# Layer-0 input loaded in query-tile order, with a separate load of the residual copy and its semaphore and step tables

A Trainium2 kernel in raw Bass, reviewed for correctness before it was run.

## The reference

~~~python
import numpy as np
import jax
import jax.numpy as jnp
def _softmax(x, axis=-1):
    return jax.nn.softmax(x, axis=axis)
def _gelu(x):
    return jax.nn.gelu(x, approximate=True)
def _silu(x):
    return jax.nn.silu(x)
def _sigmoid(x):
    return jax.nn.sigmoid(x)
def _layernorm(x, axis=-1, eps=1e-05):
    m = jnp.mean(x, axis=axis, keepdims=True)
    v = jnp.var(x, axis=axis, keepdims=True)
    return (x - m) / jnp.sqrt(v + eps)
def _scatter_add(tgt, idx, src, axis=0):
    return tgt.at[idx].add(src)
def _segment_sum(src, seg, n):
    return jax.ops.segment_sum(src, seg, n)
kernel_name = 'mk_conv_seq_d2_conv_nchw256_r2_a24d8c'
def setup_inputs(seed: int=0):
    np.random.seed(seed)
    _w = jnp.asarray
    def _rec_inputs():
        import jax
        import jax.numpy as jnp
        _gk = jax.random.key(seed)
        x = 7.22e-05 + 1 * jax.random.normal(jax.random.fold_in(_gk, 1), (8, 128, 32, 32), jnp.float32)
        return x
    x = _rec_inputs()
    def _L0_conv_setup():
        import jax, jax.numpy as jnp
        import numpy as np
        C = 128
        def _conv1x1(x, w, b):
            return jnp.einsum('oc,bchw->bohw', w, x) + b[None, :, None, None]
        key = jax.random.key(seed)
        ks = jax.random.split(key, 10)
        scale = 1.0 / np.sqrt(C)
        inp = {'x': jax.random.normal(ks[0], (8, C, 32, 32), dtype=jnp.float32), 'theta_w': jax.random.uniform(ks[1], (C, C), jnp.float32, -scale, scale), 'theta_b': jax.random.uniform(ks[2], (C,), jnp.float32, -scale, scale), 'phi_w': jax.random.uniform(ks[3], (C, C), jnp.float32, -scale, scale), 'phi_b': jax.random.uniform(ks[4], (C,), jnp.float32, -scale, scale), 'g_w': jax.random.uniform(ks[5], (C, C), jnp.float32, -scale, scale), 'g_b': jax.random.uniform(ks[6], (C,), jnp.float32, -scale, scale), 'wz_w': jax.random.uniform(ks[7], (C, C), jnp.float32, -scale, scale), 'wz_b': jax.random.uniform(ks[8], (C,), jnp.float32, -scale, scale), 'w': jnp.float32(0.5)}
        return inp
    _L0_conv_all = _L0_conv_setup()
    _L0_conv_in = {k: v for k, v in _L0_conv_all.items() if k in ('theta_w', 'theta_b', 'phi_w', 'phi_b', 'g_w', 'g_b', 'wz_w', 'wz_b', 'w')}
    del _L0_conv_all
    def _L1_conv_setup():
        import jax, jax.numpy as jnp
        import numpy as np
        B, C, H, W = (4, 128, 32, 32)
        CK = C // 8
        key = jax.random.key(seed)
        ks = jax.random.split(key, 9)
        s = 0.02
        return {'x': jax.random.normal(ks[0], (B, C, H, W), dtype=jnp.float32), 'Wq': jax.random.normal(ks[1], (CK, C), dtype=jnp.float32) * s, 'bq': jnp.zeros((CK,), dtype=jnp.float32), 'Wk': jax.random.normal(ks[2], (CK, C), dtype=jnp.float32) * s, 'bk': jnp.zeros((CK,), dtype=jnp.float32), 'Wv': jax.random.normal(ks[3], (C, C), dtype=jnp.float32) * s, 'bv': jnp.zeros((C,), dtype=jnp.float32), 'gamma': jnp.asarray(0.01, dtype=jnp.float32), 'Wf': jax.random.normal(ks[4], (C, 2 * C), dtype=jnp.float32) * s, 'bf': jnp.zeros((C,), dtype=jnp.float32)}
    _L1_conv_all = _L1_conv_setup()
    _L1_conv_in = {k: v for k, v in _L1_conv_all.items() if k in ('Wq', 'bq', 'Wk', 'bk', 'Wv', 'bv', 'gamma', 'Wf', 'bf')}
    del _L1_conv_all
    return {'x': x, 'L0_conv_theta_w': _L0_conv_in['theta_w'], 'L0_conv_theta_b': _L0_conv_in['theta_b'], 'L0_conv_phi_w': _L0_conv_in['phi_w'], 'L0_conv_phi_b': _L0_conv_in['phi_b'], 'L0_conv_g_w': _L0_conv_in['g_w'], 'L0_conv_g_b': _L0_conv_in['g_b'], 'L0_conv_wz_w': _L0_conv_in['wz_w'], 'L0_conv_wz_b': _L0_conv_in['wz_b'], 'L0_conv_w': _L0_conv_in['w'], 'L1_conv_Wq': _L1_conv_in['Wq'], 'L1_conv_bq': _L1_conv_in['bq'], 'L1_conv_Wk': _L1_conv_in['Wk'], 'L1_conv_bk': _L1_conv_in['bk'], 'L1_conv_Wv': _L1_conv_in['Wv'], 'L1_conv_bv': _L1_conv_in['bv'], 'L1_conv_gamma': _L1_conv_in['gamma'], 'L1_conv_Wf': _L1_conv_in['Wf'], 'L1_conv_bf': _L1_conv_in['bf']}
def reference(x, L0_conv_theta_w, L0_conv_theta_b, L0_conv_phi_w, L0_conv_phi_b, L0_conv_g_w, L0_conv_g_b, L0_conv_wz_w, L0_conv_wz_b, L0_conv_w, L1_conv_Wq, L1_conv_bq, L1_conv_Wk, L1_conv_bk, L1_conv_Wv, L1_conv_bv, L1_conv_gamma, L1_conv_Wf, L1_conv_bf):
    import jax
    import jax.numpy as jnp
    def _L0_conv_ref(x, theta_w, theta_b, phi_w, phi_b, g_w, g_b, wz_w, wz_b, w):
        import jax, jax.numpy as jnp
        import numpy as np
        C = 128
        def _conv1x1(x, w, b):
            return jnp.einsum('oc,bchw->bohw', w, x) + b[None, :, None, None]
        B, Ch, H, W = x.shape
        N = H * W
        theta = _conv1x1(x, theta_w, theta_b).reshape(B, Ch, N)
        phi = _conv1x1(x, phi_w, phi_b).reshape(B, Ch, N)
        g = _conv1x1(x, g_w, g_b).reshape(B, Ch, N)
        scores = jnp.einsum('bcn,bcm->bnm', theta, phi)
        attn = jax.nn.softmax(scores, axis=-1)
        y = jnp.einsum('bnm,bcm->bnc', attn, g)
        y = y.reshape(B, Ch, H, W)
        z = (1.0 - w) * x + w * _conv1x1(y, wz_w, wz_b)
        return z
    def _L1_conv_ref(x, Wq, bq, Wk, bk, Wv, bv, gamma, Wf, bf):
        import jax, jax.numpy as jnp
        import numpy as np
        B, C, H, W = (4, 128, 32, 32)
        CK = C // 8
        b, c, h, w = x.shape
        n = h * w
        xf = x.reshape(b, c, n)
        q = jnp.einsum('oc,bcn->bon', Wq, xf) + bq[None, :, None]
        k = jnp.einsum('oc,bcn->bon', Wk, xf) + bk[None, :, None]
        v = jnp.einsum('oc,bcn->bon', Wv, xf) + bv[None, :, None]
        d_k = q.shape[1]
        att = jnp.einsum('bdi,bdj->bij', q, k) / jnp.sqrt(jnp.asarray(d_k, x.dtype))
        att = jax.nn.softmax(att, axis=-1)
        out = jnp.einsum('bcj,bij->bci', v, att).reshape(b, c, h, w)
        out = gamma * out
        cat = jnp.concatenate([out, x], axis=1)
        fused = jnp.einsum('oc,bchw->bohw', Wf, cat) + bf[None, :, None, None]
        return fused
    def _gn(v, G=32, eps=1e-05):
        B_, C_, H_, W_ = v.shape
        g = v.reshape(B_, G, C_ // G, H_, W_)
        m = jnp.mean(g, axis=(2, 3, 4), keepdims=True)
        s = jnp.var(g, axis=(2, 3, 4), keepdims=True)
        return ((g - m) / jnp.sqrt(s + eps)).reshape(v.shape)
    def _ln_c(v, eps=1e-06):
        m = jnp.mean(v, axis=1, keepdims=True)
        s = jnp.var(v, axis=1, keepdims=True)
        return (v - m) / jnp.sqrt(s + eps)
    def _ln_t(v, eps=1e-05):
        m = jnp.mean(v, axis=-1, keepdims=True)
        s = jnp.var(v, axis=-1, keepdims=True)
        return (v - m) / jnp.sqrt(s + eps)
    def _to_tokens(v):
        B_, C_, H_, W_ = v.shape
        return v.reshape(B_, C_, H_ * W_).transpose(0, 2, 1)
    def _from_tokens(t, like):
        B_, C_, H_, W_ = like.shape
        return t.transpose(0, 2, 1).reshape(B_, C_, H_, W_)
    x = _L0_conv_ref(x, L0_conv_theta_w, L0_conv_theta_b, L0_conv_phi_w, L0_conv_phi_b, L0_conv_g_w, L0_conv_g_b, L0_conv_wz_w, L0_conv_wz_b, L0_conv_w)
    x = _L1_conv_ref(x, L1_conv_Wq, L1_conv_bq, L1_conv_Wk, L1_conv_bk, L1_conv_Wv, L1_conv_bv, L1_conv_gamma, L1_conv_Wf, L1_conv_bf)
    return x
_drawn_inputs = setup_inputs
def setup_inputs(seed=0):
    import zlib
    import numpy as np
    out = dict(_drawn_inputs(seed))
    spreads = {'L1_conv_bq': (0.0, 2.0),
     'L1_conv_bk': (0.0, 2.0),
     'L1_conv_bv': (0.0, 2.0),
     'L1_conv_bf': (0.0, 0.1)}
    factors = {'L0_conv_phi_b': 64.0, 'L1_conv_Wq': 64.0, 'L1_conv_Wk': 64.0, 'L1_conv_Wv': 64.0}
    for name, (base, spread) in spreads.items():
        noise = np.random.default_rng([zlib.crc32(name.encode()), seed]).standard_normal(out[name].shape)
        drawn = base * np.exp(spread * noise) if base else spread * noise
        out[name] = jnp.asarray(drawn.astype(out[name].dtype))
    for name, factor in factors.items():
        out[name] = (out[name] * factor).astype(out[name].dtype)
    return out
~~~

## The kernel before

This version passed the check below.

Parts that the change does not touch are left out, as marked.

~~~python
from contextlib import ExitStack
import concourse.bass as bass
from concourse import mybir
B, C, N, CK = 8, 128, 1024, 16
P = 128
HALF = N // 2
TPB = HALF // P
KT = N // P
CPB = 4
ROW = 32
KROWS = 3 * ROW
BLOCKS = []
for _i in range(B + 2):
    if _i < B:
        BLOCKS.append((0, _i, 0))
    _between = [(1, _i - 2, 1)] if 0 <= _i - 2 else []
    _second = [(0, _i, 1)] if _i < B else []
    BLOCKS += _second + _between if _i == B - 1 else _between + _second
    if 0 <= _i - 1 < B:
        BLOCKS.append((1, _i - 1, 0))
UNITS = TPB * len(BLOCKS)
PERIOD = 16
LOOP_FROM, LOOP_TRIPS = 20, 5
LOOP_TO = LOOP_FROM + PERIOD * LOOP_TRIPS
LAST_STEP = UNITS + 5
def block_index(layer, b, h):
    return BLOCKS.index((layer, b, h))
def _schedule():
    at = {k: ([], []) for k in range(LAST_STEP)}
    def put(k, when, *groups):
        at[k][when].extend(groups)
    for n in range(4):
# ... lines 33 to 57 left out
    for i in range(2, B):
# ... lines 59 to 82 left out
        put(k + 15, 1, ("v", i - 1, 3))
    t = LOOP_FROM + PERIOD * (B - 3)
    put(t + 6, 1, ("f", B - 2, 0))
    put(t + 7, 1, ("qk", B - 2, 0))
# ... lines 87 to 100 left out
    put(t + 19, 1, ("r", B - 2, 0))
    for n in range(4):
        put(t + 20 + n, 1, ("v", B - 1, n))
    put(t + 24, 1, ("r", B - 2, 1))
    put(t + 25, 1, ("f", B - 1, 1))
    put(t + 27, 1, ("r", B - 1, 0))
    put(t + 30, 1, ("r", B - 1, 1))
    return at
SCHEDULE = _schedule()
ORDER = {}
for _k in range(LAST_STEP):
    for _g in SCHEDULE[_k][0] + SCHEDULE[_k][1]:
        ORDER[_g] = len(ORDER)
LOOP_GROUPS = sum(len(SCHEDULE[k][0] + SCHEDULE[k][1]) for k in range(LOOP_FROM))
GROUPS_PER_PERIOD = sum(len(SCHEDULE[k][0] + SCHEDULE[k][1]) for k in range(LOOP_FROM, LOOP_FROM + PERIOD))
HURRIED = {0: (6, 6, 7, 7), 1: (10, 10, 11, 11), 30: (126, 126, 127, 127), 31: (128, 128, 130, 131)}
VALUE_STEPS = [HURRIED.get(gb, tuple(TPB * gb + 6 + c for c in range(CPB))) for gb in range(len(BLOCKS))]
SPLIT_V = {k: (b, n // 2) for k in range(LAST_STEP) for kind, b, n in SCHEDULE[k][0] + SCHEDULE[k][1]
           if kind == "v" and n % 2 == 1 and not (n == 1 and LOOP_FROM <= k < LOOP_TO)}
SPLIT_V.update({LOOP_FROM + PERIOD * i + 14: (i + 1, 0) for i in range(LOOP_TRIPS)})
SPLIT_X = {3: 1, 14: 2, **{LOOP_FROM + PERIOD * (i - 2) + 9: i + 1 for i in range(2, B - 1)}}
KEEP_X = {0: 0, 5: 1, **{LOOP_FROM + PERIOD * (i - 2) + 5: i for i in range(2, B)}}
LOAD_X = {0: 1, 6: 2, **{LOOP_FROM + PERIOD * (i - 2) + 7: i + 1 for i in range(2, B - 1)}}
WARM_UP = 9
W_THETA, W_PHI, W_G, W_Z, W_F2, W_F1, W_V, W_Q = range(0, 8 * P, P)
W_K = W_Q + CK
W_COLS = 7 * P + 2 * CK
SPLIT_COLS = 5 * P
def build(nc, x, weights_t, columns, qk_bias, g_bias, gates, out):
    f32, f32r = mybir.dt.float32, mybir.dt.float32r
    ALU, ACT, AX = mybir.AluOpType, mybir.ActivationFunctionType, mybir.AxisListType
    with ExitStack() as ctx:
        def sb(name, shape, dt=f32):
            return ctx.enter_context(nc.sbuf_tensor(name, shape, dt))
        def sem(name):
            return ctx.enter_context(nc.semaphore(name))
        w_all = sb("w_all", [P, W_COLS])
        w_parts = sb("w_parts", [P, 2, SPLIT_COLS], f32r)
        w_hi, w_lo = w_parts[:, 0, :], w_parts[:, 1, :]
        wqk = sb("wqk", [P, 4, ROW])
        wqk_hi = sb("wqk_hi", [P, P], f32r)
        wqk_lo = sb("wqk_lo", [P, P], f32r)
        wv = sb("wv", [P, P])
        wv_parts = sb("wv_parts", [P, 2, P], f32r)
        f_bias = sb("f_bias", [P, 1])
        g_bias_rows = sb("g_bias_rows", [P, P])
        col = sb("col", [P, 5])
        qk_b = sb("qk_b", [P, 2])
        gate = sb("gate", [P, 2])
        keep = sb("keep", [P, 2])
        ident = sb("ident", [P, P])
        ones = sb("ones", [P, P])
        ones_r = sb("ones_r", [P, P], f32r)
        zero = sb("zero", [P, 1])
        warm = sb("warm", [P, 1])
        x_raw = sb("x_raw", [P, N])
        x_hi = sb("x_hi", [P, N], f32r)
        x_lo = sb("x_lo", [P, N], f32r)
        x_keep_0 = sb("x_keep_0", [P, N])
        x_keep = sb("x_keep", [P, N])
        theta_hi = sb("theta_hi", [P, N], f32r)
        theta_lo = sb("theta_lo", [P, N], f32r)
# ... lines 163 to 172 left out
        probs = sb("probs", [P, 2, N])
        pt_hi = sb("pt_hi", [P, 2, KT, HALF], f32r)
        pt_lo = sb("pt_lo", [P, 2, KT, HALF], f32r)
        neg_max = sb("neg_max", [P, 4])
# ... lines 177 to 205 left out
            return {B - 2: (x_hi, x_lo), B - 1: (g_hi, g_lo)}.get(b, (v_hi, v_lo))
        def f_of(b):
            return x_keep_0 if b == B - 2 else f_part
        scores = ctx.enter_context(nc.psum_tensor("scores", [P, 2, N], f32))
        trans = ctx.enter_context(nc.psum_tensor("trans", [P, N], f32))
        accum = ctx.enter_context(nc.psum_tensor("accum", [P, HALF], f32))
        misc = ctx.enter_context(nc.psum_tensor("misc", [P, HALF], f32))
        weights_loaded = sem("weights_loaded")
        rest_loaded = sem("rest_loaded")
        small_loaded = sem("small_loaded")
        x_loaded = sem("x_loaded")
        ident_ready = sem("ident_ready")
        consts_ready = sem("consts_ready")
        zero_ready = sem("zero_ready")
        w_split = sem("w_split")
        rest_split = sem("rest_split")
        wqk_made = sem("wqk_made")
        wqk_split = sem("wqk_split")
        setup_done = sem("setup_done")
        wv_split = sem("wv_split")
        x_split = sem("x_split")
        x_kept = sem("x_kept")
        scores_ready = sem("scores_ready")
        max_ready = sem("max_ready")
        probs_ready = sem("probs_ready")
        trans_ready = sem("trans_ready")
        pt_hi_ready = sem("pt_hi_ready")
        pt_lo_ready = sem("pt_lo_ready")
        pv_done = sem("pv_done")
        accum_drained = sem("accum_drained")
        r_inv_ready = sem("r_inv_ready")
        misc_ready = sem("misc_ready")
        misc_drained = sem("misc_drained")
        qk_hi_ready = sem("qk_hi_ready")
        q_lo_ready = sem("q_lo_ready")
        k_copied = sem("k_copied")
        proj_split = sem("proj_split")
        first_ready = sem("first_ready")
        first_hi = sem("first_hi")
        x_first = [sem("x_first_0"), sem("x_first_1")]
        x_first_hi = sem("x_first_hi")
        r_split = sem("r_split")
        keep_made = sem("keep_made")
# ... lines 249 to 258 left out
        def units(k, it):
            return k + 1 + PERIOD * it
        def banks(k, bank, it):
            return 2 * k + bank + 1 + 2 * PERIOD * it
        def blocks(gb, it):
            return gb + 1 + (PERIOD // TPB) * it
        def chunks(gb, c, it):
            return CPB * gb + c + 1 + PERIOD * it
        def groups(group, it):
            n = ORDER[group]
            if not isinstance(it, int) and n < LOOP_GROUPS:
# ... lines 270 to 278 left out
        def cols(h):
            return slice(h * HALF, (h + 1) * HALF)
        def f(ap):
            return ap.bitcast(f32)
        def steps(engine, emit):
            for k in range(LOOP_FROM):
                emit(k, 0)
            with engine.Fori(0, LOOP_TRIPS) as it:
                for k in range(LOOP_FROM, LOOP_FROM + PERIOD):
                    emit(k, it)
            for k in range(LOOP_TO, LAST_STEP):
# ... lines 290 to 293 left out
        def last_of_slot(gb):
            layer, b, h = BLOCKS[gb]
            return block_index(layer, b - 1, h) if b else gb - PERIOD // TPB
        def last_result(pair):
            return scores[:, 0, pair * HALF:pair * HALF + 2 * P]
        def last_cols(pair):
            return slice(HALF + pair * 2 * P, HALF + (pair + 1) * 2 * P)
        def drained_block(k):
            ended = [gb for gb in range(len(BLOCKS)) if VALUE_STEPS[gb][-1] == k - 1]
            return ended[0] if ended else None
        def quarter_free(engine, kind, b, h, it):
            if kind == "g" and b == 1:
                engine.wait_ge(g_split, halves(0, h, it, 2))
            elif kind == "g" and b > 1:
                engine.wait_ge(v_split, halves(b - 2, h, it, 2))
            elif kind == "v" and b < B - 1:
                engine.wait_ge(g_split, halves(b + 1, h, it, 2))
            elif kind == "v":
                engine.wait_ge(v_split, halves(b - 1, h, it, 2))
        def value_quarter(quarter):
            full = values_full[:, :].rearrange("p (q n c) -> p q n c", q=4, n=2)
            main, cross = (misc[:, :].rearrange("p (n s c) -> p n s c", n=2, s=2)[:, :, s, :] for s in (0, 1))
            return full[:, quarter, :, :], main, cross
        def summed_block(k):
            gb, off = divmod(k - 5, TPB)
            return gb if off == 0 and 0 <= gb < len(BLOCKS) else None
        block = ctx.enter_context(nc.Block())
        @block.sync
        def _(sp):
            for h in range(2):
                sp.dma_start(x_raw[:, cols(h)], x[0, :, cols(h)]).then_inc(x_first[h], 16)
            sp.dma_start(col[:, :], columns).then_inc(small_loaded, 16)
            sp.dma_start(qk_b[:, :], qk_bias).then_inc(small_loaded, 16)
            sp.dma_start(gate[:, :], gates.partition_broadcast(P)).then_inc(small_loaded, 16)
            sp.dma_start(g_bias_rows[:, :], g_bias.partition_broadcast(P)).then_inc(small_loaded, 16)
            sp.dma_start(w_all[:, 2 * P:W_COLS], weights_t[:, 2 * P:W_COLS]).then_inc(rest_loaded, 16)
            def emit(k, it):
                if k in LOAD_X:
                    b = LOAD_X[k]
                    sp.wait_ge(x_kept, b + it)
                    sp.dma_start(x_raw[:, :], x[b + it]).then_inc(x_loaded, 16)
                gb = drained_block(k)
                if gb is not None and BLOCKS[gb][0] == 1:
                    _, b, h = BLOCKS[gb]
                    sp.wait_ge(out_ready, out_count(gb, it))
                    if gb < len(BLOCKS) - 1:
                        sp.dma_start(out[b + it, :, cols(h)], o_sb[:, cols(h)]).then_inc(stored[h], 16)
                    else:
                        sp.dma_start(out[b, :, last_cols(0)], o_sb[:, last_cols(0)]).then_inc(stored[h], 16)
                        sp.wait_ge(out_ready, out_count(gb, it) + 1)
                        sp.dma_start(out[b, :, last_cols(1)], o_sb[:, last_cols(1)]).then_inc(stored[h], 16)
            steps(sp, emit)
            sp.wait_ge(stored[0], 16 * B)
            sp.wait_ge(stored[1], 16 * (B + 1))
        @block.tensor
        def _(pe):
            def three(dst, hi_l, lo_l, hi_r, lo_r):
                nc.tensor.matmul(dst, hi_l, hi_r, start=True, stop=False)
                nc.tensor.matmul(dst, hi_l, lo_r, start=False, stop=False)
                return nc.tensor.matmul(dst, lo_l, hi_r, start=False, stop=True)
            def unit_scores(k, it):
                layer, b, h = BLOCKS[k // TPB]
                t = k % TPB
                if k >= 2:
                    pe.wait_ge(probs_ready, units(k - 2, it))
                if t == 0 and layer == 0:
                    pe.wait_ge(proj_split, projection("phi", b, 0, it))
                if t == 0 and layer == 1:
                    pe.wait_ge(misc_drained, groups(("qk", b, 1), it))
                    pe.wait_ge(q_lo_ready, halves(b, 1, it))
                    pe.wait_ge(k_copied, halves(b, 1, it))
                for half in range(2):
                    if t == 0 and layer == 0 and half == 1:
                        pe.wait_ge(proj_split, projection("phi", b, 1, it))
                    dst = scores[:, k % 2, cols(half)]
                    if layer == 0:
                        queries = slice(TPB * h + t, N, KT)
                        (t_hi, t_lo), (p_hi, p_lo) = theta_of(b), phi_of(b)
                        last = three(dst, t_hi[:, queries], t_lo[:, queries], p_hi[:, cols(half)], p_lo[:, cols(half)])
                    else:
                        q0 = h * HALF + t * P
                        last = nc.tensor.matmul(dst, q_of(b)[0:KROWS, q0:q0 + P], k_of(b)[0:KROWS, cols(half)],
                                                start=True, stop=True)
                last.then_inc(scores_ready, 1)
            def unit_transposes(k, it):
                pe.wait_ge(probs_ready, units(k, it))
                for bank in range(2):
                    if k >= 1:
                        pe.wait_ge(pt_lo_ready, banks(k - 1, bank, it))
                    for n in range(4 * bank, 4 * bank + 4):
                        last = nc.tensor.transpose(trans[:, n * P:(n + 1) * P], probs[:, k % 2, n * P:(n + 1) * P],
                                                   ident[:, :])
                    last.then_inc(trans_ready, 1)
            def value_chunk(gb, c, it):
                layer, b, h = BLOCKS[gb]
                hi, lo = g_of(b) if layer == 0 else v_of(b)
                last_block = gb == len(BLOCKS) - 1
                if c == 0:
                    if not last_block:
                        pe.wait_ge(pt_lo_ready, banks(TPB * gb + TPB - 1, 1, it))
                    pe.wait_ge(g_split if layer == 0 else v_split, halves(b, 1, it, 2))
                    if gb and not last_block:
                        pe.wait_ge(accum_drained, blocks(gb - 1, it))
                tiles, queries = range(2 * c, 2 * c + 2), slice(0, HALF)
                if last_block:
                    pair, part = divmod(c, 2)
                    pe.wait_ge(pt_lo_ready, banks(TPB * gb + 2 * pair + 1, part, it))
                    tiles, queries = range(4 * part, 4 * part + 4), slice(pair * 2 * P, (pair + 1) * 2 * P)
                dst = last_result(pair) if last_block else accum[:, :]
                for n in tiles:
                    tile = slice(n * P, (n + 1) * P)
                    p_hi, p_lo = pt_hi[:, gb % 2, n, queries], pt_lo[:, gb % 2, n, queries]
                    nc.tensor.matmul(dst, hi[:, tile], p_hi, start=(n == 0), stop=False)
                    nc.tensor.matmul(dst, hi[:, tile], p_lo, start=False, stop=False)
                    last = nc.tensor.matmul(dst, lo[:, tile], p_hi, start=False, stop=(n == KT - 1))
                last.then_inc(pv_done, 1)
            def small(group, it):
                kind, b, h = group
                if ORDER[group]:
                    pe.wait_ge(misc_drained, ORDER[group] + GROUPS_PER_PERIOD * it)
                if kind in ("theta", "phi"):
                    w0 = W_THETA if kind == "theta" else W_PHI
                    pe.wait_ge(x_split, 2 * (b + 1) + 2 * it)
                    last = three(misc[:, :], w_hi[:, w0:w0 + P], w_lo[:, w0:w0 + P], x_hi[:, cols(h)], x_lo[:, cols(h)])
                elif kind in ("g", "v"):
                    if kind == "g":
                        pe.wait_ge(x_split, 2 * (b + 1) + 2 * it)
                        m_hi, m_lo, w = x_hi, x_lo, w_parts[:, :, W_G:W_G + P]
                    else:
# ... lines 423 to 461 left out
            for h in range(2):
                pe.wait_ge(x_split, h + 1)
                for i, w0 in enumerate((W_THETA, W_PHI)):
                    three(scores[:, i, cols(h)], w_hi[:, w0:w0 + P], w_lo[:, w0:w0 + P],
# ... lines 466 to 485 left out
        def _(act):
            act.dma_start(w_all[:, 0:2 * P], weights_t[:, 0:2 * P]).then_inc(weights_loaded, 16)
            act.wait_ge(consts_ready, 1)
            nc.scalar.activation(warm[:, :], ones[:, 0:1], ACT.Exp)
            for h in range(2):
                act.wait_ge(x_first[h], 16)
                nc.scalar.activation(x_hi[:, cols(h)], x_raw[:, cols(h)], ACT.Copy).then_inc(x_first_hi, 1)
            act.wait_ge(small_loaded, 64)
            for n, (h, i) in enumerate(((0, 0), (0, 1), (1, 0), (1, 1))):
                act.wait_ge(first_ready, n + 1)
                hi, _ = theta_of(0) if i == 0 else phi_of(0)
                nc.scalar.activation(hi[:, cols(h)], scores[:, i, cols(h)], ACT.Identity,
                                     bias=col[:, i:i + 1]).then_inc(first_hi, 1)
            def unit_exp(k, it):
                gb, t = divmod(k, TPB)
                act.wait_ge(max_ready, units(k, it))
                if k >= 2:
                    act.wait_ge(trans_ready, banks(k - 2, 1, it))
                if t == 0 and gb >= 5:
                    act.wait_ge(r_inv_ready, blocks(last_of_slot(gb), it))
                nc.scalar.activation(probs[:, k % 2, :], scores[:, k % 2, :], ACT.Exp, bias=neg_max[:, k % 4:k % 4 + 1],
                                     accum_out=row_sum[:, slot(gb), t:t + 1]).then_inc(probs_ready, 1)
            def unit_hi(k, it):
                gb, t = divmod(k, TPB)
                for bank in range(2):
                    act.wait_ge(trans_ready, banks(k, bank, it))
                    if t == 0 and bank == 0 and gb >= 2:
                        act.wait_ge(pv_done, chunks(gb - 2, CPB - 1, it))
                    nc.scalar.activation(pt_hi[:, gb % 2, 4 * bank:4 * bank + 4, t * P:(t + 1) * P],
                                         trans[:, cols(bank)].rearrange("p (n q) -> p n q", n=4),
                                         ACT.Copy).then_inc(pt_hi_ready, 1)
            def small(group, it):
                kind, b, h = group
                if kind not in ("theta", "phi", "v", "qk", "f", "r"):
                    return
                act.wait_ge(misc_ready, groups(group, it))
                if kind == "v":
                    quarter, main, _ = value_quarter(h)
                    if h % 2 == 0:
                        quarter_free(act, kind, b, h // 2, it)
                    nc.scalar.activation(quarter, main, ACT.Copy).then_inc(v_copied, 1)
                    return
                if kind in ("theta", "phi"):
                    c = 0 if kind == "theta" else 1
                    if projection(kind, b, h, 0) > 4:
                        act.wait_ge(proj_split, projection(kind, b, h, it) - 4)
                    nc.scalar.activation(proj_full[:, h, :], misc[:, :], ACT.Identity,
                                         bias=col[:, c:c + 1]).then_inc(misc_drained, 1)
                elif kind == "qk":
                    q, k = q_of(b), k_of(b)
                    nc.scalar.activation(q[0:KROWS, cols(h)], misc[0:KROWS, :], ACT.Identity,
                                         bias=qk_b[0:KROWS, 0:1]).then_inc(qk_hi_ready, 1)
                    nc.scalar.activation(k[0:ROW, cols(h)], misc[KROWS:P, :], ACT.Identity,
                                         bias=qk_b[KROWS:P, 0:1]).then_inc(qk_hi_ready, 1)
                elif kind == "f":
                    if h == 1 and not isinstance(it, int):
                        act.wait_ge(v_split, halves(b, 0, it, 2))
                    elif b > 0 and b != B - 2:
                        last = (1, b - 2 if b == B - 1 else b - 1, h)
                        act.wait_ge(out_ready, out_count(block_index(*last), it))
                    if (b, h) == (0, 0):
                        act.wait_ge(setup_done, 1)
                    nc.scalar.activation(f_of(b)[:, cols(h)], misc[:, :], ACT.Identity,
                                         bias=f_bias[:, :]).then_inc(misc_drained, 1)
                else:
                    nc.scalar.activation(r_rows[:, :], misc[:, :], ACT.Copy).then_inc(misc_drained, 1)
            def keep_x(b, it):
                act.wait_ge(x_split, 2 * b + 2 + 2 * it)
                if b >= 2:
                    act.wait_ge(misc_drained, groups(("z", b - 1, 1), it))
                dst = x_keep_0 if b == 0 else x_keep
                nc.scalar.activation(dst[:, :], x_raw[:, :], ACT.Identity, scale=keep[:, 0:1],
                                     bias=keep[:, 1:2]).then_inc(x_kept, 1)
            def emit(k, it):
                gb = drained_block(k)
                if gb is not None and BLOCKS[gb][0] == 0:
                    _, b, h = BLOCKS[gb]
                    act.wait_ge(pv_done, chunks(gb, CPB - 1, it))
                    if b > 0:
                        act.wait_ge(misc_ready, groups(("y", b - 1, h), it))
                    nc.scalar.activation(ut[:, h, :], accum[:, :], ACT.Copy).then_inc(accum_drained, 1)
                if 0 <= k - 2 < UNITS:
                    unit_hi(k - 2, it)
                if 0 <= k - 1 < UNITS:
                    unit_exp(k - 1, it)
                for group in SCHEDULE[k][0] + SCHEDULE[k][1]:
                    small(group, it)
                if k in KEEP_X:
                    if k == 0:
                        act.wait_ge(keep_made, 2)
                    keep_x(KEEP_X[k], it)
            steps(act, emit)
        @block.vector
        def _(dve):
            nc.vector.memset(ones[:, :], 1.0).then_inc(consts_ready, 1)
            nc.vector.memset(ones_r[:, :].bitcast(f32), 1.0).then_inc(consts_ready, 1)
            nc.vector.memset(wqk[:, :, :], 0.0).then_inc(wqk_made, 1)
            dve.wait_ge(weights_loaded, 16)
            nc.vector.tensor_copy(w_hi[:, 0:2 * P], w_all[:, 0:2 * P]).then_inc(w_split, 1)
            dve.wait_ge(w_split, 1)
            nc.vector.tensor_tensor(w_lo[:, 0:2 * P], w_all[:, 0:2 * P], f(w_hi[:, 0:2 * P]),
                                    ALU.subtract).then_inc(w_split, 1)
            for h in range(2):
                dve.wait_ge(x_first_hi, h + 1)
                nc.vector.tensor_tensor(x_lo[:, cols(h)], x_raw[:, cols(h)], f(x_hi[:, cols(h)]),
                                        ALU.subtract).then_inc(x_split, 1)
            dve.wait_ge(small_loaded, 64)
            for n, (h, i) in enumerate(((0, 0), (0, 1), (1, 0), (1, 1))):
                dve.wait_ge(first_hi, n + 1)
                hi, lo = theta_of(0) if i == 0 else phi_of(0)
                nc.vector.scalar_tensor_tensor(lo[:, cols(h)], scores[:, i, cols(h)], col[:, i:i + 1], f(hi[:, cols(h)]),
                                               ALU.add, ALU.subtract).then_inc(proj_split, 2)
            def late_setup():
# ... lines 599 to 602 left out
                for n in range(4):
                    w0, scale = (W_Q, CK ** -0.5) if n < 3 else (W_K, 1.0)
                    nc.vector.tensor_scalar(wqk[:, n, 0:CK], w_all[:, w0:w0 + CK], scale, None,
                                            ALU.mult).then_inc(wqk_made, 1)
                dve.wait_ge(wqk_made, 5)
# ... lines 608 to 626 left out
            def small(group, it):
# ... lines 628 to 630 left out
                if kind == "qk":
# ... lines 632 to 637 left out
                    nc.vector.scalar_tensor_tensor(k[three, cols(h)], misc[KROWS:P, :], qk_b[0:ROW, 1:2],
                                                   f(k[0:ROW, cols(h)]), ALU.add, ALU.subtract).then_inc(misc_drained, 1)
                    nc.vector.tensor_copy(k[two, cols(h)], f(k[0:ROW, cols(h)])).then_inc(k_copied, 1)
                    return
                dve.wait_ge(misc_ready, groups(group, it))
                four = misc[:, :].rearrange("p (n c) -> p n c", n=4)
                if kind in ("g", "v"):
# ... lines 645 to 651 left out
                    else:
                        dve.wait_ge(v_copied, 4 * b + h + 1 + 4 * it)
                    nc.vector.tensor_tensor(quarter, cross, quarter, ALU.add).then_inc(misc_drained, 1)
                elif kind == "y":
                    if 2 * b + h:
# ... lines 657 to 659 left out
                    nc.vector.tensor_tensor(y_full[:, :].rearrange("p (n c) -> p n c", n=4), four,
                                            r_inv[:, slot(gb), :].unsqueeze(2).broadcast_to([P, 4, P]),
                                            ALU.mult).then_inc(misc_drained, 1)
                elif kind == "z":
                    if 2 * b + h:
                        dve.wait_ge(z_split, halves(b, h, it, 2) - 2)
                    dve.wait_ge(x_kept, b + 1 + it)
                    keep_of = x_keep_0 if b == 0 else x_keep
                    nc.vector.scalar_tensor_tensor(z_full[:, :], misc[:, :], gate[:, 0:1], keep_of[:, cols(h)],
                                                   ALU.mult, ALU.add).then_inc(misc_drained, 1)
                else:
                    nc.vector.scalar_tensor_tensor(f_bias[:, :], misc[:, P:P + 1], gate[:, 1:2], col[:, 4:5],
                                                   ALU.mult, ALU.add).then_inc(setup_done, 1)
                    nc.vector.tensor_scalar(wv[:, :], misc[:, 0:P], gate[:, 1:2], None,
                                            ALU.mult).then_inc(misc_drained, 1)
                    dve.wait_ge(misc_drained, groups(group, it))
                    nc.vector.tensor_copy(wv_parts[:, 0, :], wv[:, :]).then_inc(wv_split, 1)
                    dve.wait_ge(wv_split, 1)
                    nc.vector.tensor_tensor(wv_parts[:, 1, :], wv[:, :], f(wv_parts[:, 0, :]), ALU.subtract).then_inc(wv_split, 1)
            def emit(k, it):
                gb = drained_block(k)
                if gb is not None and BLOCKS[gb][0] == 1:
                    _, b, h = BLOCKS[gb]
                    dve.wait_ge(misc_drained, groups(("r", b, h), it))
                    if b > 0:
                        dve.wait_ge(stored[h], 16 * b + 16 * it)
# ... lines 686 to 689 left out
                    else:
                        dve.wait_ge(misc_drained, groups(("f", b, h), it))
                        for pair in range(2):
                            dve.wait_ge(pv_done, chunks(gb, 2 * pair + 1, it))
# ... lines 694 to 700 left out
                if gb is not None:
                    dve.wait_ge(probs_ready, units(TPB * gb + TPB - 1, it))
                    nc.vector.reciprocal(r_inv[:, slot(gb), :], row_sum[:, slot(gb), :]).then_inc(r_inv_ready, 1)
                if 0 <= k - 2 < UNITS:
# ... lines 705 to 716 left out
        def _(pool):
# ... lines 718 to 722 left out
            def split_x(b, it):
                pool.wait_ge(x_loaded, 16 * b + 16 * it)
                pool.wait_ge(misc_ready, groups(("g", b - 1, 3), it))
                round_to(x_hi[:, :], x_raw[:, :]).then_inc(x_split, 1)
                pool.wait_ge(x_split, 2 * b + 1 + 2 * it)
                nc.gpsimd.tensor_tensor(x_lo[:, :], x_raw[:, :], f(x_hi[:, :]), ALU.subtract).then_inc(x_split, 1)
            def parts(full, hi, lo, done, count):
                round_to(hi, full).then_inc(done, 1)
                pool.wait_ge(done, count - 1)
                nc.gpsimd.tensor_tensor(lo, full, f(hi), ALU.subtract).then_inc(done, 1)
            def small(group, it):
# ... lines 734 to 736 left out
                if kind == "g":
                    if h % 2 == 0:
                        return
                    h = h // 2
                pool.wait_ge(misc_drained, groups(group, it))
                if kind in ("theta", "phi"):
                    hi, lo = (theta_hi, theta_lo) if kind == "theta" else (phi_hi, phi_lo)
# ... lines 744 to 750 left out
                elif kind == "y":
                    if 2 * b + h:
                        last = ("z", b, 0) if h else ("z", b - 1, 1)
                        pool.wait_ge(misc_ready, groups(last, it))
                    parts(y_full[:, :], y_hi[:, :], y_lo[:, :], y_split, halves(b, h, it, 2))
                else:
                    if b > 0:
                        readers = [(kind, b - 1, h) for kind in ("qk", "f")] + [("v", b - 1, 2 * h + 1)]
                        last = max(readers, key=ORDER.get)
                        pool.wait_ge(misc_ready, groups(last, it))
                    parts(z_full[:, :], z_hi[:, cols(h)], z_lo[:, cols(h)], z_split, halves(b, h, it, 2))
            def split_v(b, h, it):
                pool.wait_ge(misc_drained, groups(("v", b, 2 * h + 1), it))
                if b > 0 and b != B - 2:
                    last = (0, b, 1) if b == B - 1 else (1, b - 1, 1)
# ... lines 766 to 768 left out
            def emit(k, it):
# ... lines 770 to 772 left out
                if gb is not None and BLOCKS[gb][0] == 1:
# ... lines 774 to 782 left out
                    pool.wait_ge(r_split, 2 * n + 4 * it)
                    eye = ident[:, :].unsqueeze(1).broadcast_to([P, TPB, P])
                    for diag, r in ((diag_hi, f(r_hi[:, :])), (diag_lo, r_lo[:, :])):
                        nc.gpsimd.tensor_tensor(diag[:, :].rearrange("p (n q) -> p n q", n=TPB), eye,
                                                r.unsqueeze(2).broadcast_to([P, TPB, P]), ALU.mult).then_inc(diag_ready, 1)
                for group in SCHEDULE[k][0] + SCHEDULE[k][1]:
                    small(group, it)
                gb = drained_block(k)
                if gb is not None and BLOCKS[gb][0] == 1 and gb < len(BLOCKS) - 1:
                    _, b, h = BLOCKS[gb]
                    pool.wait_ge(accum_drained, blocks(gb, it))
                    pool.wait_ge(misc_drained, groups(("f", b, h), it))
                    nc.gpsimd.tensor_tensor(o_sb[:, cols(h)], o_sb[:, cols(h)], f_of(b)[:, cols(h)],
                                            ALU.add).then_inc(out_ready, 1)
# ... lines 797 to 799 left out
            nc.gpsimd.affine_select(out=ident[:, :], in_=ident[:, :], compare_op=ALU.not_equal, fill=1.0, base=0,
                                    pattern=[[-1, P]], channel_multiplier=1).then_inc(ident_ready, 1)
            rest = slice(2 * P, SPLIT_COLS)
            pool.wait_ge(rest_loaded, 16)
            nc.gpsimd.tensor_copy(w_hi[:, rest], w_all[:, rest]).then_inc(rest_split, 1)
            pool.wait_ge(rest_split, 1)
            nc.gpsimd.tensor_tensor(w_lo[:, rest], w_all[:, rest], f(w_hi[:, rest]), ALU.subtract).then_inc(rest_split, 1)
            pool.wait_ge(small_loaded, 64)
            nc.gpsimd.tensor_scalar(keep[:, 0:1], gate[:, 0:1], -1.0, 1.0, ALU.mult, ALU.add).then_inc(keep_made, 1)
            nc.gpsimd.tensor_tensor(keep[:, 1:2], gate[:, 0:1], col[:, 2:3], ALU.mult).then_inc(keep_made, 1)
            steps(pool, emit)
def kernel(x, L0_conv_theta_w, L0_conv_theta_b, L0_conv_phi_w, L0_conv_phi_b, L0_conv_g_w, L0_conv_g_b,
           L0_conv_wz_w, L0_conv_wz_b, L0_conv_w, L1_conv_Wq, L1_conv_bq, L1_conv_Wk, L1_conv_bk, L1_conv_Wv,
           L1_conv_bv, L1_conv_gamma, L1_conv_Wf, L1_conv_bf):
    import numpy as np
    import concourse.bacc as bacc
    from concourse.bass_utils import run_bass_kernel_spmd
    def a(v):
        return np.asarray(v)
    f1, f2 = a(L1_conv_Wf)[:, :C], a(L1_conv_Wf)[:, C:]
    qk = np.zeros((P, 2), np.float32)
    for n in range(4):
        qk[ROW * n:ROW * n + CK, 0] = a(L1_conv_bq) if n < 3 else a(L1_conv_bk)
    qk[0:CK, 1] = a(L1_conv_bk)
    arrays = {
        "x": np.ascontiguousarray(a(x).reshape(B, C, N)),
        "weights_t": np.ascontiguousarray(np.concatenate(
            [a(L0_conv_theta_w).T, a(L0_conv_phi_w).T, a(L0_conv_g_w).T, a(L0_conv_wz_w).T, f2.T, f1.T,
             a(L1_conv_Wv), a(L1_conv_Wq).T, a(L1_conv_Wk).T], axis=1)),
        "columns": np.ascontiguousarray(np.stack(
            [a(L0_conv_theta_b), a(L0_conv_phi_b), a(L0_conv_wz_b), a(L1_conv_bv), a(L1_conv_bf)], axis=1)),
        "qk_bias": qk,
        "g_bias": np.ascontiguousarray(a(L0_conv_g_b)),
        "gates": np.stack([a(L0_conv_w), a(L1_conv_gamma)]),
    }
    nc = bacc.Bacc("TRN2", target_bir_lowering=False, num_devices=1)
    args = [nc.dram_tensor(f"{name}_dram", v.shape, mybir.dt.from_np(v.dtype), kind="ExternalInput").ap()
            for name, v in arrays.items()]
    out = nc.dram_tensor("out_dram", (B, C, N), mybir.dt.float32, kind="ExternalOutput").ap()
    build(nc, *args, out)
    r = run_bass_kernel_spmd(nc, [{f"{name}_dram": v for name, v in arrays.items()}], core_ids=[0])
    return r.results[0]["out_dram"].reshape(B, C, 32, 32)
~~~

## The change

The host supplies a second copy of x, `x_tiles`, whose positions are regrouped so that the 128 queries of each layer-0 unit lie side by side. The stationary operand of the score matmuls then becomes a contiguous slice instead of one with a step of eight elements. The residual term still needs the original order, so the sync engine loads `x` straight into `x_keep_0` or `x_keep`, and the scalar engine applies scale and bias there in place. `x_raw` is thereby free for the next image as soon as it has been split.

~~~diff
--- before.py
+++ after.py
@@ -118,16 +118,17 @@
 SPLIT_V = {k: (b, n // 2) for k in range(LAST_STEP) for kind, b, n in SCHEDULE[k][0] + SCHEDULE[k][1]
            if kind == "v" and n % 2 == 1 and not (n == 1 and LOOP_FROM <= k < LOOP_TO)}
 SPLIT_V.update({LOOP_FROM + PERIOD * i + 14: (i + 1, 0) for i in range(LOOP_TRIPS)})
 SPLIT_X = {3: 1, 14: 2, **{LOOP_FROM + PERIOD * (i - 2) + 9: i + 1 for i in range(2, B - 1)}}
-KEEP_X = {0: 0, 5: 1, **{LOOP_FROM + PERIOD * (i - 2) + 5: i for i in range(2, B)}}
+FETCH_X = {0: 0, 2: 1, **{LOOP_FROM + PERIOD * (i - 2) + 4: i for i in range(2, B)}}
+KEEP_X = {1: 0, 5: 1, **{LOOP_FROM + PERIOD * (i - 2) + 8: i for i in range(2, B)}}
 LOAD_X = {0: 1, 6: 2, **{LOOP_FROM + PERIOD * (i - 2) + 7: i + 1 for i in range(2, B - 1)}}
 WARM_UP = 9
 W_THETA, W_PHI, W_G, W_Z, W_F2, W_F1, W_V, W_Q = range(0, 8 * P, P)
 W_K = W_Q + CK
 W_COLS = 7 * P + 2 * CK
 SPLIT_COLS = 5 * P
-def build(nc, x, weights_t, columns, qk_bias, g_bias, gates, out):
+def build(nc, x, x_tiles, weights_t, columns, qk_bias, g_bias, gates, out):
     f32, f32r = mybir.dt.float32, mybir.dt.float32r
     ALU, ACT, AX = mybir.AluOpType, mybir.ActivationFunctionType, mybir.AxisListType
     with ExitStack() as ctx:
         def sb(name, shape, dt=f32):
@@ -223,8 +224,9 @@
         wqk_split = sem("wqk_split")
         setup_done = sem("setup_done")
         wv_split = sem("wv_split")
         x_split = sem("x_split")
+        x_fetched = sem("x_fetched")
         x_kept = sem("x_kept")
         scores_ready = sem("scores_ready")
         max_ready = sem("max_ready")
         probs_ready = sem("probs_ready")
@@ -320,19 +322,27 @@
         block = ctx.enter_context(nc.Block())
         @block.sync
         def _(sp):
             for h in range(2):
-                sp.dma_start(x_raw[:, cols(h)], x[0, :, cols(h)]).then_inc(x_first[h], 16)
+                sp.dma_start(x_raw[:, cols(h)], x_tiles[0, :, cols(h)]).then_inc(x_first[h], 16)
             sp.dma_start(col[:, :], columns).then_inc(small_loaded, 16)
             sp.dma_start(qk_b[:, :], qk_bias).then_inc(small_loaded, 16)
             sp.dma_start(gate[:, :], gates.partition_broadcast(P)).then_inc(small_loaded, 16)
             sp.dma_start(g_bias_rows[:, :], g_bias.partition_broadcast(P)).then_inc(small_loaded, 16)
             sp.dma_start(w_all[:, 2 * P:W_COLS], weights_t[:, 2 * P:W_COLS]).then_inc(rest_loaded, 16)
             def emit(k, it):
                 if k in LOAD_X:
                     b = LOAD_X[k]
-                    sp.wait_ge(x_kept, b + it)
-                    sp.dma_start(x_raw[:, :], x[b + it]).then_inc(x_loaded, 16)
+                    sp.wait_ge(x_split, 2 * b + 2 * it)
+                    sp.dma_start(x_raw[:, :], x_tiles[b + it]).then_inc(x_loaded, 16)
+                if k in FETCH_X:
+                    b = FETCH_X[k]
+                    if b == 1:
+                        sp.wait_ge(x_fetched, 16)
+                    if b >= 2:
+                        sp.wait_ge(misc_drained, groups(("z", b - 1, 1), it))
+                    dst = x_keep_0 if b == 0 else x_keep
+                    sp.dma_start(dst[:, :], x[b + it]).then_inc(x_fetched, 16)
                 gb = drained_block(k)
                 if gb is not None and BLOCKS[gb][0] == 1:
                     _, b, h = BLOCKS[gb]
                     sp.wait_ge(out_ready, out_count(gb, it))
@@ -366,9 +376,9 @@
                     if t == 0 and layer == 0 and half == 1:
                         pe.wait_ge(proj_split, projection("phi", b, 1, it))
                     dst = scores[:, k % 2, cols(half)]
                     if layer == 0:
-                        queries = slice(TPB * h + t, N, KT)
+                        queries = slice((TPB * h + t) * P, (TPB * h + t + 1) * P)
                         (t_hi, t_lo), (p_hi, p_lo) = theta_of(b), phi_of(b)
                         last = three(dst, t_hi[:, queries], t_lo[:, queries], p_hi[:, cols(half)], p_lo[:, cols(half)])
                     else:
                         q0 = h * HALF + t * P
@@ -549,13 +559,11 @@
                                          bias=f_bias[:, :]).then_inc(misc_drained, 1)
                 else:
                     nc.scalar.activation(r_rows[:, :], misc[:, :], ACT.Copy).then_inc(misc_drained, 1)
             def keep_x(b, it):
-                act.wait_ge(x_split, 2 * b + 2 + 2 * it)
-                if b >= 2:
-                    act.wait_ge(misc_drained, groups(("z", b - 1, 1), it))
+                act.wait_ge(x_fetched, 16 * (b + 1) + 16 * it)
                 dst = x_keep_0 if b == 0 else x_keep
-                nc.scalar.activation(dst[:, :], x_raw[:, :], ACT.Identity, scale=keep[:, 0:1],
+                nc.scalar.activation(dst[:, :], dst[:, :], ACT.Identity, scale=keep[:, 0:1],
                                      bias=keep[:, 1:2]).then_inc(x_kept, 1)
             def emit(k, it):
                 gb = drained_block(k)
                 if gb is not None and BLOCKS[gb][0] == 0:
@@ -570,9 +578,9 @@
                     unit_exp(k - 1, it)
                 for group in SCHEDULE[k][0] + SCHEDULE[k][1]:
                     small(group, it)
                 if k in KEEP_X:
-                    if k == 0:
+                    if k == 1:
                         act.wait_ge(keep_made, 2)
                     keep_x(KEEP_X[k], it)
             steps(act, emit)
         @block.vector
@@ -822,8 +830,9 @@
         qk[ROW * n:ROW * n + CK, 0] = a(L1_conv_bq) if n < 3 else a(L1_conv_bk)
     qk[0:CK, 1] = a(L1_conv_bk)
     arrays = {
         "x": np.ascontiguousarray(a(x).reshape(B, C, N)),
+        "x_tiles": np.ascontiguousarray(a(x).reshape(B, C, P, KT).transpose(0, 1, 3, 2).reshape(B, C, N)),
         "weights_t": np.ascontiguousarray(np.concatenate(
             [a(L0_conv_theta_w).T, a(L0_conv_phi_w).T, a(L0_conv_g_w).T, a(L0_conv_wz_w).T, f2.T, f1.T,
              a(L1_conv_Wv), a(L1_conv_Wq).T, a(L1_conv_Wk).T], axis=1)),
         "columns": np.ascontiguousarray(np.stack(
~~~

## The check

The check is the build for the chip, then a run in the instruction-level simulator with its race detector on. The run must end, and the outputs must be finite and agree with the reference within bounds. The ways it can end:

A. it passes
B. a data race: two accesses to the same memory (SBUF, PSUM or DRAM) that nothing orders, a PSUM bank conflict among them
C. a semaphore race: a wait that different increments can meet, or an increment or clear that is not ordered with a wait and can change what the wait sees
D. deadlock or hang: instructions wait on each other for ever, whether the build finds the cycle, the simulator stops, or the run times out
E. NaN or inf turns up in an output or on the way
F. wrong values: finite, but they differ from the reference by more than the check allows
G. a read of memory that was never written or still holds another tile's data, or an access out of bounds
H. the build refuses the kernel: no space, an operand or instruction that the hardware rules do not allow, or a check of the builder such as low-precision accumulation
I. the chip stops the program with an error

## The review, before the run

**Layout.** `x_tiles` holds x[p*8 + j] at position j*128 + p. The old slice `slice(TPB * h + t, N, KT)` picked p*8 + j with j = 4h + t. The new slice picks j*128 + p, which is the same query in the same row.

Keys are now permuted. `phi` and `g` both come from the same `x_hi`/`x_lo`, and softmax and the value sum do not depend on key order. The value tiles must match the 128-column tiles of `probs`; they did before, and both sides move together. z is formed from `x_keep`, which comes from the unpermuted `x`. Layer 1 sees only z. The dict order x, x_tiles, weights_t matches the signature of `build`.

**theta reuse.** Block h now reads only half h of theta. Waits written for reads of the whole of theta still cover this subset.

**x_raw.** Its readers are now only the splits. Image b−1 brings `x_split` to 2b: two increments from DVE for image 0, then two per image from Pool. The load waits `sp.wait_ge(x_split, 2 * b + 2 * it)`:
- k=0 waits for 2, and k=6 waits for 4.
- Loop step 27 waits for 6+2·it with b=3+it, which loads images 3 to 7.

For image 0, ACT's read of `x_raw` is covered through `x_first_hi`, because DVE waits for it before making `x_lo`. Load b+1 cannot start before load b was consumed, so `x_loaded` has one DMA in flight.

**x_keep / x_keep_0.** The fetch steps are 0, 2, 24 (in the loop, images 2 to 6) and 104 (image 7). The keep steps are 1, 5, 28 and 108.
- From b=2 the DMA waits `misc_drained` for ("z", b-1, 1). That z follows z(b-1, 0) on DVE and follows `x_kept` ≥ b, so both the old reads and ACT's old in-place write are over.
- ACT waits `x_fetched` 16(b+1)+16·it, then reads and writes the same elements.
- DVE waits `x_kept` b+1+it, as before.
- Image 1 is the first use of `x_keep`, so nothing earlier needs protecting.
- The reuse of `x_keep_0` by `f_of(B - 2)` comes at step 106, long after image 0.

**x_fetched counts.** Eight fetches give 128, and the last wait is 16·8. The Trainium skill page "DMA: Bandwidth & Descriptors" warns that two DMAs in flight on one semaphore can meet a wait too early. Here `if b == 1: sp.wait_ge(x_fetched, 16)` separates the first two. For b ≥ 2, the z wait implies that the previous fetch was kept, hence complete.

**Deadlock.** This is the place of least trust, because SP is in order and now waits for z before later stores and loads.
- z(b-1, 1) follows the layer-0 drain at offset 2 of the period. The old code made ACT wait for it at offset 5, so it depends on no ACT work after that step. ACT now waits at offset 8, which is looser.
- Before the fetch at offset 4, SP has only older work: the previous trip's fetch at step 24, store at step 26, load at step 27 and store at step 34. None of these needs this trip's z.
- The stores at steps 26 and 34 come later in SP's order, and z does not wait for them. In the tail, DVE's `stored` wait at step 106 needs 80, supplied by stores inside the loop.
- z(i, 0) cannot run before the drain at offset 10, so keep at 8 precedes it. For image 0 this is 1 against 8, for image 1 it is 5 against 18, and for image 7 it is 108 against 110.

**Lost ordering.** Loads no longer follow `x_kept`, but nothing else reads `x_raw`. The fetch before each loop load still waits for z. ACT lost its direct `x_split` and `misc_drained` waits; the latter reaches it through SP, the DMA and `x_fetched`. `o_sb` ordering is untouched.

**Build and numerics.** There is one more semaphore and no new SBUF. The DMA slices are plain and the stationary operand is contiguous. Only the key summation order changes.

Chances: A 92%, B 2.5%, C 1%, D 2%, E 0.3%, F 1.2%, G 0.3%, H 0.5%, I 0.2%.

Forecast: A

## The result

The version passed the check. It also gave the right result on a Trainium2 chip.

## An earlier try

An earlier version of this change failed with a semaphore race:

~~~text
SemaphoreRace: Activation (I-2342) waits for semaphore $114 x_fetched >= 16, which can be met by SP (I-61) (incremented it to 16) and also by SP (I-62) (incremented it to 32): on hardware the wait may pass after either.
~~~

From that version to this one:

~~~diff
--- before.py
+++ after.py
@@ -330,18 +330,20 @@
             sp.dma_start(g_bias_rows[:, :], g_bias.partition_broadcast(P)).then_inc(small_loaded, 16)
             sp.dma_start(w_all[:, 2 * P:W_COLS], weights_t[:, 2 * P:W_COLS]).then_inc(rest_loaded, 16)
             def emit(k, it):
                 if k in LOAD_X:
                     b = LOAD_X[k]
                     sp.wait_ge(x_split, 2 * b + 2 * it)
                     sp.dma_start(x_raw[:, :], x_tiles[b + it]).then_inc(x_loaded, 16)
                 if k in FETCH_X:
                     b = FETCH_X[k]
+                    if b == 1:
+                        sp.wait_ge(x_fetched, 16)
                     if b >= 2:
                         sp.wait_ge(misc_drained, groups(("z", b - 1, 1), it))
                     dst = x_keep_0 if b == 0 else x_keep
                     sp.dma_start(dst[:, :], x[b + it]).then_inc(x_fetched, 16)
                 gb = drained_block(k)
                 if gb is not None and BLOCKS[gb][0] == 1:
                     _, b, h = BLOCKS[gb]
                     sp.wait_ge(out_ready, out_count(gb, it))
                     if gb < len(BLOCKS) - 1:
~~~

## Which parts matter

Each of these was run through the same check:

- the change without its part at lines 324 to 324 (from `sp.dma_start(x_raw[:, cols(h)], x[0, :, cols(h)]).then_inc(x_first[h],`) of the kernel before: gave wrong values ("output 0 (8, 128, 32, 32): relative error 7.732e-02 (under 2e-2 is asked for); farthest at (0, 120, 13, 26): 0.3853144347667694 for 0.23155981302261353")
- the change without its part at lines 333 to 370 (from `sp.wait_ge(x_kept, b + it)`) of the kernel before: deadlocked ("DeadlockException: Deadlock detected! / simulate(): machine quiescent with 14 timeline(s) still parked — deadlock: /   core 0 I-189: parked on SemWait { wait: SyncWait { sync_type: semaphore, id: 118, ant_name: Some("probs_ready"), wait_mode: sem_ge_imm, wait_value: Some(2), wait_reg: None }, receive_overhead_ns: 12 }")
- the change without its part at lines 553 to 557 (from `act.wait_ge(x_split, 2 * b + 2 + 2 * it)`) of the kernel before: failed with a data race ("RaceCondition: Single-core race (core 0) / READ(x_raw) without proper synchronization with prior op WRITE(x_raw) that updates x_loaded to 16, but this READ only waited on x_loaded >= 0. The prior op is SDMA packets on HWDGE queue of SP (qSPDynamicHW) engines 0,1,2,3,4,5,6,7,8,9,10,11,12,13,14,15 (#7 on engine 0). / Prior Instruction I-60 :  SP DMACopy wait:S[x_split]>=2 out=[dt.float32@x_raw_set:[[1024, 128], [1, 1024]]] in=[dt.float32@x_tiles_dram_set+131072:[[1024, 128], [1, 1024]]] queue=qSPDynamicHW mode=Copy oob_is_err=True cce_op=AluOpType.bypass s")

## Why

**The two fetches that share `x_fetched`.** This place failed in the earlier try. SP fetches image 0 in step 0 and image 1 in step 2, and both add 16 to `x_fetched`. ACT waits `act.wait_ge(x_fetched, 16 * (b + 1) + 16 * it)`, which is 16 for image 0. In the earlier version SP issued the second fetch without waiting for the first to land. The tool reported that the wait for 16 can be met by I-61 and also by I-62.

The only difference between that version and this one is `if b == 1:` with `sp.wait_ge(x_fetched, 16)`. SP now issues the second fetch only after the first has counted in full, so only the first can bring the value to 16. The failure and the pass, two lines apart, settle this place.

For `b >= 2` the ordering comes by a longer way. SP waits for `groups(("z", b - 1, 1), it)`. DVE makes that z only after `dve.wait_ge(x_kept, b + 1 + it)`, and ACT raises `x_kept` only after its own `x_fetched` wait. So the previous wait is over before the next fetch starts. The passing run agrees. Removing this wait was not run.

**`x_raw`.** The load now waits `sp.wait_ge(x_split, 2 * b + 2 * it)` and no longer `x_kept`. That is enough only because `keep_x` has stopped reading `x_raw`. With the old `keep_x` put back, the run failed with a data race: a READ of `x_raw` not synchronised with I-60, the load from `x_tiles` at offset 131072, which is image 1 (128 × 1024). By the code, that read is ACT's keep of image 0; the printed text does not name it.

**The fetch and the keep belong together.** The part from `sp.wait_ge(x_kept, b + it)`, lines 333 to 370, holds the new load and the new query slice as well as the fetch. Without it, nothing increments `x_fetched`. In code order, ACT runs `unit_exp(0)` in step 1, then `keep_x(0)` in the same step, then `unit_exp(1)` in step 2. ACT therefore stops in `keep_x(0)` with `probs_ready` at 1. SP stands at the old step-0 load, waiting for `x_kept` to reach 1. The report shows a wait for `probs_ready` of 2, which fits. Which engine I-189 belongs to is not printed.

**Layout.** The reference reshapes y from [n, c] to channels, so row n = 8p + j lands in channel p, columns j·128 to j·128 + 127. Tile j must therefore hold rows 8p + j. `x_tiles` puts them at j·128 + p, and the new slice takes exactly those columns. When image 0 alone was loaded from `x`, the result had a relative error of 7.732e-02, farthest in image 0. Keys and values move together, so their order drops out of the softmax sum. The residual must stay in the old order, which is why it is loaded from `x`. Loading it from `x_tiles` was not run.

**SP as an in-order engine.** The fetch at offset 4 stands before the stores at offsets 6 and 14. Blocks ending in steps 21 and 29 are drained at 22 and 30, so z(b−1, 1) follows offset 2, and z(b, 0) follows offset 10, after the keep at offset 8. The run ended, so no cycle exists at these steps. The schedule lines for z are left out above, so how much room there is, and what other offsets would do, is not settled. Whether the contiguous slice is faster is also not shown.

## On a chip

The version gave the right result on a Trainium2 chip, so what stays open is whether that holds under every DMA timing. The Trainium skill page "DMA: Bandwidth & Descriptors" says that two DMAs in flight on one semaphore can satisfy a wait before the first has fully landed; by the code, the wait for 16 and the z waits keep that from arising on `x_fetched`, but no number of repeated chip runs is shown.

## The review in hindsight

The forecast was right. The deciding step was the count on `x_fetched`: the review saw that two DMAs on one semaphore are dangerous, pointed to "`if b == 1: sp.wait_ge(x_fetched, 16)` separates the first two", and closed the later images through the z wait and `x_kept`. The earlier try failed exactly there, without that line.

Two more of its steps are borne out by runs. It noted that the readers of `x_raw` "are now only the splits"; with the old `keep_x` restored, the load races. It worked out the position j*128 + p for the queries; with image 0 in the old order, the values are wrong.

It named deadlock on SP as the place of least trust. The only deadlock shown comes from leaving out the fetch altogether, along with the new load and slice, so it does not test the offsets that the review counted. No real flaw is found.

## What to carry to other kernels

When one DMA is split into two streams, go through every semaphore that gains a new producer and check that no later DMA can raise it before the DMAs that an earlier threshold counts have counted in full; the first trips before the loop may lack the wait that the steady state has. When a buffer's release is moved to an earlier event, list its readers again, since a single reader that the new event does not cover can race. When the host reorders data to make a slice contiguous, check every load of that buffer, the first image's separate load included.
